# A change to a kernel

A Trainium2 kernel in Tile. Each change is traced through the code before it is run; then its result is given, and at the end why.

## The inputs

From the reference program:

~~~python
kernel_name = 'mk_gnn_preln_d1_gnn_r16_5f8bbf'
~~~

The reference program's inputs, by name, type and shape:

~~~text
x: float32 [6250, 256]
src: int32 [100000]
dst: int32 [100000]
L0_gnn_W1_self: float32 [256, 512]
L0_gnn_W1_neigh: float32 [256, 512]
L0_gnn_b1: float32 [512]
L0_gnn_W2_pool: float32 [512, 512]
L0_gnn_b2_pool: float32 [512]
L0_gnn_W2_self: float32 [512, 512]
L0_gnn_W2_neigh: float32 [512, 512]
L0_gnn_b2: float32 [512]
L0_gnn_W3_neigh: float32 [512, 512]
L0_gnn_b3: float32 [512]
L0_gnn_W4_self: float32 [512, 512]
L0_gnn_W4_neigh: float32 [512, 512]
L0_gnn_b4: float32 [512]
L0_gnn_W_fc: float32 [512, 256]
L0_gnn_b_fc: float32 [256]
~~~

## The kernel

This version passes the check below. Parts that the changes do not touch are left out, as marked.

~~~python
import math
from contextlib import ExitStack, nullcontext
import concourse.bass as bass
import concourse.tile as tile
from concourse import mybir
from concourse.masks import make_identity
from concourse._compat import with_exitstack
F32 = mybir.dt.float32
BF16 = mybir.dt.bfloat16
F16 = mybir.dt.float16
F8 = mybir.dt.float8e4
F32R = mybir.dt.float32r
# ... lines 13 to 16 left out
PSUM = bass.MemoryType.PSUM
DRAM = bass.MemoryType.DRAM
P = 128
EPS = 1e-5
PAD = 8191
G = 4
# ... lines 23 to 29 stand in the diff
EARLY_AT = 310
def _edges_below(n, E, N):
# ... lines 32 to 64 left out
):
    nc = tc.nc
    N, FI = x.shape
    E = src.shape[0]
    FH = W1_self.shape[1]
    FO = W_fc.shape[1]
    NT = (N + P - 1) // P
    NFULL = N // P
    NREM = N - NFULL * P
    NP = NT * P
    T = (E + P - 1) // P
    EP = T * P
    KI = FI // P
    KH = FH // P
    LG = 7
# ... lines 80 to 90 left out
    JC = g_of[HUB[0]][0] * G // P
# ... lines 92 to 96 left out
    for d in range(NT):
        m, s = _edges_below(d * P, E, N)
        m1, s1 = _edges_below((d + 1) * P, E, N)
        lo, hi = max(0.0, m - s) if d else 0.0, m1 + s1
        bl = [b for b in range(NB) if offs[b + 1] > lo and (offs[b] < hi or b == 0)]
        if d == NT - 1 and NB - 1 not in bl:
# ... lines 103 to 114 stand in the diff
    nrow = 0
    for w0, w1_ in ((0, NW1), (NW1, NW)):
        for k in range(k_of[w0]):
# ... lines 118 to 122 left out
        nrow += -nrow % P
    RB = nrow // P
# ... lines 125 to 131 stand in the diff
    tab_a = dram.tile([H4, P, NT, P // 2], BF16, name="tab_a")
    xq = dram.tile([NP, FO], F32, name="xq")
# ... lines 134 to 143 left out
    stash_k = dram.tile([P, 3, RB * P], F32, name="stash_k")
# ... lines 145 to 163 left out
    ident_b = const.tile([P, P], BF16, name="ident_b")
    nc.vector.tensor_copy(ident_b, ident)
    ident_r = const.tile([P, P], F32R, name="ident_r")
# ... lines 167 to 171 left out
    iota_b = const.tile([P, P], BF16, name="iota_bf")
    nc.gpsimd.iota(iota_b, pattern=[[1, P]], base=0, channel_multiplier=0,
                   allow_small_or_imprecise_dtypes=True)
    iota_w = const.tile([P, NT * WIN], F16, name="iota_w")
    nc.gpsimd.iota(iota_w, pattern=[[1, NT * WIN]], base=0, channel_multiplier=0,
                   allow_small_or_imprecise_dtypes=True)
    pidx = const.tile([P, 1], F32, name="pidxf")
    nc.gpsimd.iota(pidx, pattern=[[0, 1]], base=0, channel_multiplier=1,
                   allow_small_or_imprecise_dtypes=True)
    one = const.tile([P, 1], F32, name="onef")
    nc.vector.memset(one, 1.0)
    root = const.tile([P, 1], F32, name="root")
    nc.scalar.activation(root, one, AF.Sqrt)
# ... lines 185 to 191 stand in the diff
    npair = sum(g1 - g0 + 1 for g0, g1 in g_of)
    M = const.tile([P, npair], F32, name="M")
    m_at = []
    at = 0
# ... lines 196 to 205 left out
    def bank(pool, tag, name, shape=None, bufs=None):
        t = pool.tile([P, FH], F32, tag=one_tag.get(id(pool), tag), name=name, **({"bufs": bufs} if bufs else {}))
        if shape is None:
            return t
        n = math.prod(shape)
# ... lines 211 to 217 stand in the diff
            nc.scalar.dma_start(wl, w[m * P : (m + 1) * P, :])
            wT = wp.tile([P, k_n, P], F32, name="wT", bufs=1)
            pt = bank(pst, "pt", "pt_w", (k_n, P))
            for k in range(k_n):
                nc.tensor.transpose(pt[:, k, :], wl[:, k * P : (k + 1) * P], ident)
            for _ in range(lag):
                yield
            nc.scalar.copy(wT, pt)
            pm = bank(psm, "pm", "pm_w", (rhs.shape[2],))
            for k in range(k_n):
                nc.tensor.matmul(pm, wT[:, k, :], rhs[:, k, :],
# ... lines 229 to 235 stand in the diff
        for k in range(KH):
            nc.tensor.matmul(pm, b[:, k : k + 1].to_broadcast([P, P]), rhs[:, k, :],
# ... lines 238 to 256 left out
    def halves(v, F, put):
        hi, lo = put[:, :F], put[:, F:]
        nc.scalar.copy(hi, v)
        nc.vector.tensor_sub(lo, v, hi.bitcast(F32))
    def merged(*lists):
        keyed = [((i + 1.0) / len(l), n, i, f) for n, l in enumerate(lists)
                 for i, f in enumerate(l)]
        return [f for _, _, _, f in sorted(keyed, key=lambda v: v[:3])]
# ... lines 265 to 285 stand in the diff
                    if k == 0:
                        hold[0] = bank(psb, "pb", "pb", (NT * WIN,))
                    nc.tensor.matmul(hold[0], hots[0], hots[1], start=(k == 0),
                                     stop=(k == k_of[w] - 1))
                    if k == k_of[w] - 1:
# ... lines 291 to 295 left out
                        if w % WT == WT - 1:
# ... lines 297 to 324 stand in the diff
                    held["pb"] = bank(psb, "pb", "pb", (2 * NT, WIN2))
                pb = held["pb"]
# ... lines 327 to 329 left out
                def copy(pb=pb):
                    c = (v - 1) * WIN2
                    nc.scalar.copy(
                        A[:, :, c : c + 2 * WIN2].rearrange("p s (i c) -> p i s c", c=WIN2),
                        pb.rearrange("p (i s) c -> p i s c", s=NT), saturate=True)
                    if v == WT2 - 1:
# ... lines 336 to 342 stand in the diff
                if i == 1:
                    for f in copies[:2]:
                        f()
                    del copies[:2]
                    copies.insert(0, copy)
                    if v == WT2 - 1:
# ... lines 349 to 355 stand in the diff
            self.work, self.hot_at = [], []
            self.done = 0
            self.hot = 0
            self.passed = 0
            self.add(work)
        def add(self, work):
            for w in work:
                if isinstance(w, tuple) and w[0]:
                    self.hot_at.append(len(self.work))
                elif not isinstance(w, tuple):
                    w = (None, w)
                self.work.append(w)
        def left(self):
            return len(self.work) - self.done
        def rest(self):
            at = set(self.hot_at[: self.hot])
            return [(None if i in at else w[0], w[1])
                    for i, w in enumerate(self.work) if i >= self.done]
        def advance(self, to):
            while self.done < min(to, len(self.work)):
                if self.work[self.done][0]:
                    self.passed += 1
                while self.hot < min(self.passed + self.look, len(self.hot_at)):
                    self.work[self.hot_at[self.hot]][0]()
                    self.hot += 1
                self.work[self.done][1]()
                self.done += 1
    ended = []
# ... lines 384 to 392 stand in the diff
        hot = {}
        pair = []
# ... lines 395 to 406 stand in the diff
        for j in range(j0, j0 + ahead):
            one_hot(j)
        for g in range(g_of[h][0], NG):
            pg = bank(psg, "pg", "pg", (2 * F if wide else F + counts,))
            n = min(G, T - g * G)
            for k in range(n):
                j = g * G + k
                X = ring[:, j % deep, :]
                gather(j)
                if j + ahead < T:
# ... lines 417 to 423 stand in the diff
                        start=(k == 0 and part == 2), stop=(k == n - 1 and part == 1),
# ... lines 425 to 428 left out
                at = j - j0 + 1
                if at > wait:
                    hub.advance(before + math.ceil((len(hub.work) - before) * (at - wait)
                                                   / (T - j0 - wait - rest)))
# ... lines 433 to 442 left out
            for d in range(h, NT):
# ... lines 444 to 447 left out
                for half in (pg[:, :F], pg[:, F:]) if wide else (pg,):
                    if d not in acc:
                        acc[d] = pool.tile([P, F + counts], F32, name="acc", bufs=3)
# ... lines 451 to 459 left out
        for t in [t for t, _ in pair] + list(todo):
# ... lines 461 to 467 stand in the diff
                hold[0] = bank(psd, "pd", "pd", (2 * F if wide else F + extra,))
            a = block(s)
# ... lines 470 to 476 stand in the diff
                if s == own:
                    nc.tensor.matmul(hold[0], ident_r if s in halved else ident_b,
                                     z[:, part * F : (part + 1) * F], start=first, stop=False)
                nc.tensor.matmul(hold[0][:, : F + c], a, z[:, part * F : (part + 1) * F + c],
                                 start=(first and s != own),
                                 stop=(s == ss[-1] and part == order[-1]))
            if s == ss[-1]:
                done(hold[0])
        return [lambda s=s: run(s) for s in ss]
    G2 = 2
    upto2 = ctx.enter_context(ExitStack())
    ahead = upto2.enter_context(tc.tile_pool(name="ahead", bufs=1, side="right"))
    xpool = upto2.enter_context(tc.tile_pool(name="xrows", bufs=3, side="right"))
# ... lines 490 to 503 left out
    def segments():
# ... lines 505 to 519 left out
        for b, tb in enumerate(BLOCKS):
# ... lines 521 to 532 left out
            nc.vector.tensor_add(fixI[:, b : b + 1], flen, pidx)
# ... lines 534 to 544 stand in the diff
    Wb = w1pool.tile([P, KI, FH], F32, name="Wb")
# ... lines 546 to 554 stand in the diff
    part0 = 8
    made = Hub(build(0, As[0], (sk1, mk1, 0), bpool, psb1, part0))
    with ExitStack() as pro:
        pst = pro.enter_context(tc.tile_pool(name="pst0", bufs=3, space=PSUM))
        psm = pro.enter_context(tc.tile_pool(name="psm0", bufs=3, space=PSUM))
        ep = pro.enter_context(tc.tile_pool(name="turn", bufs=1))
        lp = pro.enter_context(tc.tile_pool(name="fln", bufs=2))
        xts = []
        groups = [(i0, min(3, NT - i0)) for i0 in range(0, NT, 3)]
        def load_x(g):
            i0, n = groups[g]
            xt = lp.tile([P, 3, FI], F32, name="xt", bufs=5)[:, :n, :]
# ... lines 567 to 583 left out
        rS = ep.tile([P, JR - JC, P], I32, name="rS")
        nc.scalar.dma_start(rS, sflat[JC * P * P : EX].rearrange("(c p e) -> p c e", p=P, e=P))
# ... lines 586 to 592 stand in the diff
            for c in range(LG):
                nc.vector.bn_stats(sts[c], xts[g][:, c, :])
                if c == 0:
# ... lines 596 to 602 stand in the diff
            nc.scalar.activation(sd, sd, AF.Sqrt)
            norms[g] = mv, sd
# ... lines 605 to 609 left out
        def scaled(g):
            i0, LG = groups[g]
            xt = xts[g]
            mv, rs = norms.pop(g)
            nb = lp.tile([P, 3], F32, name="nb", bufs=3)[:, :LG]
            nc.vector.scalar_tensor_tensor(nb, mv[:, :, 0], -1.0, rs, op0=ALU.mult, op1=ALU.mult)
# ... lines 616 to 635 stand in the diff
        nc.vector.memset(later, float(T))
        for r, w0, n, k in spans:
            nc.gpsimd.iota(win_of[:, r : r + n], pattern=[[1, n]], base=w0,
                           channel_multiplier=0, allow_small_or_imprecise_dtypes=True)
# ... lines 640 to 646 left out
        def select(c):
            nc.vector.tensor_scalar(sel[c], win_of[:, sel_at[c] : sel_at[c] + sel[c].shape[1]],
                                    float(-c * P), pidx, op0=ALU.add, op1=ALU.is_equal)
        ones_b = ep.tile([P, 1], BF16, name="ones_b")
# ... lines 651 to 657 stand in the diff
                           channel_multiplier=wn, allow_small_or_imprecise_dtypes=True)
        cF = ep.tile([P, NC], F32, name="cF")
# ... lines 660 to 671 left out
        within = ep.tile([P, NC], F32, name="within")
# ... lines 673 to 706 left out
        def check_room():
# ... lines 708 to 724 left out
            nc.vector.tensor_reduce(bad[:1, 1:2], has, AX.X, ALU.max)
        nk = max(RB1, RB * P - RB1)
# ... lines 727 to 734 stand in the diff
            for flat in (dflat, sflat):
# ... lines 736 to 741 left out
        def window_turn(b):
# ... lines 743 to 746 left out
            pt = bank(pst, "pt", "pt_r", (2, P))
            for i in range(2):
# ... lines 749 to 755 stand in the diff
            nc.scalar.copy(mk[:, c], pt[:, 1, :])
        def window_keys(sk, mk, win):
            c = slice(0, sk.shape[1])
            nc.vector.tensor_copy(skI[:, c], mk[:, c])
            nc.vector.tensor_single_scalar(skI[:, c], skI[:, c], P - 1, op=ALU.bitwise_and)
            nc.vector.tensor_copy(sk[:, c], skI[:, c])
            nc.vector.tensor_sub(mk[:, c], mk[:, c], sk[:, c])
            nc.vector.scalar_tensor_tensor(mk[:, c], mk[:, c], float(win) / P, dw[:, c],
                                           op0=ALU.mult, op1=ALU.add)
            nc.vector.tensor_scalar(dw[:, c], dw[:, c], float(win), 1024.0, op0=ALU.is_ge,
                                    op1=ALU.mult)
            nc.vector.tensor_add(mk[:, c], mk[:, c], dw[:, c])
            nc.vector.tensor_scalar(sk[:, c], sk[:, c], -1.0, None, op0=ALU.mult)
# ... lines 769 to 821 left out
        def tail_checks(pool):
            wrong = pool.tile([P, JR, P], BF16, name="wrongf", bufs=1)
            for c in range(JR):
                nc.vector.tensor_tensor(wrong[:, c, :], rD[:, c, :], rN[:, c, :], op=ALU.is_gt)
                yield 1
            nc.vector.tensor_reduce(bad[:, 0:1], wrong, AX.XY, ALU.max)
            yield 1
            far = wrong[:, : JR - JC, :]
            for c in range(JR - JC):
                nc.vector.tensor_tensor(
                    far[:, c, :].rearrange("p (g k) -> p g k", k=G),
                    d3[:, c, :].rearrange("p (g k) -> p g k", k=G),
                    dB[:, c * P // G : (c + 1) * P // G, None].to_broadcast([P, P // G, G]),
                    op=ALU.subtract,
                )
                yield 1
            nc.vector.tensor_scalar(dT, dT, float(NP), None, op0=ALU.is_lt)
            yield 1
            lo = g_of[H1][0] * G - JC * P
            for c in range(JR - JC):
                nc.vector.scalar_tensor_tensor(far[:, c, :], far[:, c, :], float(P), d3[:, c, :],
                                               op0=ALU.is_ge, op1=ALU.mult)
                yield 1
            nc.vector.tensor_reduce(bad[:, 2:3], far.rearrange("p c e -> p (c e)")[:, lo:],
                                    AX.X, ALU.max)
            yield 1
        w2p = ep.tile([P, KH, FH], F32, name="w2pf")
        b1c = ep.tile([P, KH], F32, name="b1c")
        b2p = ep.tile([P, FH], F32, name="b2pf")
        def later_loads():
            for t, v in ((w2p, W2_pool.rearrange("(k p) f -> p k f", p=P)),
                         (b1c, b1.rearrange("(k p) -> p k", p=P)),
                         (b2p, b2_pool.rearrange("(o f) -> o f", o=1).to_broadcast([P, FH]))):
                tc.keep_in_program_order(nc.scalar.dma_start(t, v))
# ... lines 856 to 863 stand in the diff
        W1 = RB1 // P
        def rows_of_dst(g):
# ... lines 866 to 904 left out
                check_room()
# ... lines 906 to 914 stand in the diff
            stats(0)
# ... lines 916 to 925 left out
            for g in range(len(groups)):
# ... lines 927 to 944 stand in the diff
    with ExitStack() as on:
        pst = on.enter_context(tc.tile_pool(name="pst1", bufs=1, space=PSUM))
        psm = on.enter_context(tc.tile_pool(name="psm1", bufs=1, space=PSUM))
        psg = on.enter_context(tc.tile_pool(name="psg1", bufs=2, space=PSUM))
# ... lines 949 to 965 stand in the diff
                yield 1
                yield 1
                ph = bank(psm, "pm", "pm_o")
                for k in range(KI):
                    nc.tensor.matmul(ph, t[:, k, :], Wa[:, k, :], start=(k == 0),
                                     stop=(k == KI - 1))
                    yield 1
                own1[d] = wk.tile([P, FH], F32, name=f"own{d}", bufs=1)
                nc.vector.tensor_add(own1[d], ph, crow)
                yield 1
                yield 1
        def done1(d, acc):
            r = rmean[:, d : d + 1]
            nc.vector.tensor_copy(deg[:, d : d + 1], acc[:, FI : FI + 1])
# ... lines 980 to 987 left out
            yield 1
            yield 1
# ... lines 990 to 1000 stand in the diff
            nc.scalar.copy(th[:, h0:, :], pt[:, h0:, :])
            nc.sync.dma_start(tab_t[d][:, h0 * P :].rearrange("p (k n) -> p k n", n=P),
# ... lines 1003 to 1007 left out
            ph = bank(psm, "pm", "pm_hp")
# ... lines 1009 to 1014 left out
            with behind(ended):
                for k in range(KI):
                    nc.tensor.matmul(ph, th[:, KI + k, :], Wb[:, k, :], start=bool(h0 and k == 0),
                                     stop=(k == KI - 1))
            hp = wk.tile([P, FH], F32, name="hpf")
            nc.vector.tensor_add(hp, ph, own1[d] if h0 else crow)
            nc.scalar.activation(hp, hp, AF.Relu)
# ... lines 1022 to 1037 stand in the diff
            return pool.tile([P, w], dt, name="nr%d" % next(names), bufs=1)
        names = iter(range(99))
# ... lines 1040 to 1043 left out
        nc.gpsimd.iota(diff, pattern=[[1, P]], base=0, channel_multiplier=-1,
                       allow_small_or_imprecise_dtypes=True)
# ... lines 1046 to 1125 left out
    span3 = upto3.enter_context(tc.tile_pool(name="span3", bufs=1))
# ... lines 1127 to 1139 left out
    KEPT = EARLY[0]
# ... lines 1141 to 1143 left out
    with tc.tile_pool(name="fl2c", bufs=1) as ck, ExitStack() as late:
        pst = psm = late.enter_context(tc.tile_pool(name="pst2", bufs=3, space=PSUM))
        one_tag[id(pst)] = "pw"
        psd = late.enter_context(tc.tile_pool(name="psd2", bufs=2, space=PSUM))
        psb = late.enter_context(tc.tile_pool(name="psb2", bufs=2, space=PSUM))
        psr = late.enter_context(tc.tile_pool(name="psr2", bufs=1, space=PSUM))
        usA = ck.tile([P, KI, FH], F32, name="usA")
        usB = ck.tile([P, KI, FH], F32, name="usB")
        un = ck.tile([P, KH, FH], F32, name="unf")
        skR = ck.tile([P, RB * P - RB1], F32, name="skR")
        mkR = ck.tile([P, RB * P - RB1], F32, name="mkR")
# ... lines 1155 to 1158 left out
        xmore = late.enter_context(tc.tile_pool(name="xrows2", bufs=3))
# ... lines 1160 to 1175 left out
        def products2(wp):
# ... lines 1177 to 1180 left out
            bfc = load_row(wp, b_fc, FO, "bfcf")
            B4, V, us = (weights[:, i * KH * FH : (i + 1) * KH * FH].rearrange("p (k f) -> p k f", k=KH)
# ... lines 1183 to 1197 stand in the diff
            yield from bias_rows(psm, b3c, B4, qrow, b2r)
            nc.vector.tensor_add(qrow[:, :FO], qrow[:, :FO], b4r)
        wk = late.enter_context(tc.tile_pool(name="fl2", bufs=2))
# ... lines 1201 to 1426 left out
        def widened(got):
            if 1 not in got:
                got[1] = early_pool[0].tile([P, BATCH, P], F32R, name="aw", bufs=4)
                nc.scalar.copy(got[1], got[0])
# ... lines 1431 to 1454 left out
        todo = []
# ... lines 1456 to 1461 left out
        copies = []
        first = [w for d in range(H1, H4)
                 for w in build_narrow(d, (skR, mkR, RB1), npool, psb, copies)]
        hub = Hub(first, 12)
# ... lines 1466 to 1474 left out
        at = 0
        for b in reversed(range(NB)):
# ... lines 1477 to 1479 left out
            for s0 in range(0, tb, G2):
                X = (xmore if at // G2 % 2 else xpool).tile([P, G2, FH], F32, name="X2")
                for k in range(G2):
# ... lines 1483 to 1509 left out
                    if at == MADE_AT:
# ... lines 1511 to 1515 left out
                        split_pool.append(
                            top.enter_context(tc.tile_pool(name="split3", bufs=1)))
# ... lines 1518 to 1575 left out
        wide = {}
        most_wide = max([s1 - s0 for _, s0, s1 in chunks if widen(s0)])
        def widened(i):
            if i < len(chunks) and widen(chunks[i][1]):
                n = chunks[i][2] - chunks[i][1]
                wide[i] = wide_pool.tile([P, most_wide, P], F32R, name="af", bufs=ahead + 2)
                nc.scalar.copy(wide[i][:, :n, :], got[i][:, :n, :])
# ... lines 1583 to 1602 left out
    with ExitStack() as on:
        psd = on.enter_context(tc.tile_pool(name="psd3", bufs=2, space=PSUM))
        psg = on.enter_context(tc.tile_pool(name="psg3", bufs=3, space=PSUM))
        psm = on.enter_context(tc.tile_pool(name="psm3", bufs=2, space=PSUM))
# ... lines 1607 to 1612 left out
        for s0, s1 in z4_kept:
            zt = zk.tile([P, s1 - s0, 2 * FO], F32R, name=f"zt{s0}", bufs=1)
            Z4.update({s: zt[:, s - s0, :] for s in range(s0, s1)})
        with tc.tile_pool(name="fl3", bufs=2) as wk:
# ... lines 1617 to 1665 left out
            sums(wk, psg, tab_r, FH, srcE, keyE, jb, H3, done3, 11, Hub(work), wait=14, todo=todo,
# ... lines 1667 to 1669 left out
        with tc.tile_pool(name="fl4", bufs=2) as wk:
# ... lines 1671 to 1711 left out
            sums(wk, psg, tab_s, FO, srcE, keyE, jb, H4, done4, 14, hub, wait=4, todo=todo,
# ... lines 1713 to 1738 left out
    N, FI = x.shape
    E = src.shape[0]
    FH = W1_self.shape[1]
    FO = W_fc.shape[1]
    NT = (N + P - 1) // P
# ... lines 1744 to 1750 left out
    KI = FI // P
    KH = FH // P
    LG = 7
    assert NT % LG == 0 and FO == FI and 2 * FO == FH and 0 < ELAST <= T
    KEY_BITS = PAD_DST.bit_length()
    const = ctx.enter_context(tc.tile_pool(name="const", bufs=1))
    dram = ctx.enter_context(tc.tile_pool(name="dram", bufs=1, space=DRAM))
    pst = ctx.enter_context(tc.tile_pool(name="pst", bufs=2, space=PSUM))
    psm = ctx.enter_context(tc.tile_pool(name="psm", bufs=4, space=PSUM))
# ... lines 1760 to 1777 left out
    nc.gpsimd.iota(diff, pattern=[[1, P]], base=0, channel_multiplier=-1,
                   allow_small_or_imprecise_dtypes=True)
    before = const.tile([P, P], F32, name="before")
    nc.vector.tensor_scalar(before, diff, 0.0, None, op0=ALU.is_gt)
    pidx = const.tile([P, 1], F32, name="pidx")
    nc.gpsimd.iota(pidx, pattern=[[0, 1]], base=0, channel_multiplier=1,
                   allow_small_or_imprecise_dtypes=True)
# ... lines 1785 to 1816 left out
        pw = psh.tile([P, 1], F32, tag="ph", name="pw")
        nc.tensor.matmul(pw, ones, nwrong, start=True, stop=True)
        passF = ep.tile([P, 1], F32, name="passF")
        nc.vector.tensor_scalar(passF, pw, 1.0, float(KEY_BITS), op0=ALU.min, op1=ALU.mult)
# ... lines 1821 to 1836 left out
                pp = psh.tile([P, 2], F32, tag="ph", name="pp")
# ... lines 1838 to 1881 left out
        part = ep.tile([P, T], I32, name="part")
# ... lines 1883 to 1894 left out
        rows = pst.tile([P, 2, P], F32, tag="pt", name="rows")
# ... lines 1896 to 1933 left out
    w2p = load_w(wbig, W2_pool, KH, FH, "w2p")
    us = wbig.tile([P, KH, FH], F32, name="us")
# ... lines 1936 to 1938 left out
    hpool = gather1.enter_context(tc.tile_pool(name="hp", bufs=2))
    with tc.tile_pool(name="ln", bufs=3) as lp:
        for g in range(NT // LG):
            xt = lp.tile([P, LG, FI], F32, name="xt")
# ... lines 1943 to 1976 left out
    def aggregate(xp, table, run, F, G, op, beside=None):
# ... lines 1978 to 1980 left out
            X = xp.tile([P, G, F], F32, name="X")
# ... lines 1982 to 2008 left out
            pc = psm.tile([P, F], F32, tag="pm", name="pc")
# ... lines 2010 to 2012 left out
                pt = pst.tile([P, F], F32, tag="pt", name="ptc")
# ... lines 2014 to 2035 left out
    def total(pool, run, i, F, bufs=6):
# ... lines 2037 to 2046 left out
        pt = pst.tile([P, k, P], F32, tag="pt", name="pt_" + name)
# ... lines 2048 to 2058 left out
                    pt = pst.tile([P, 4, P], F32, tag="pt", name="pt_h0")
# ... lines 2060 to 2063 left out
                    pm = psm.tile([P, 4, P], F32, tag="pm", name="pm_self")
# ... lines 2065 to 2080 left out
            def product(w, rhs, put):
                for m in range(KH):
                    wl = wp.tile([P, FH], F32, name="wl", bufs=3)
                    nc.scalar.dma_start(wl, w[m * P : (m + 1) * P, :])
                    wT = wp.tile([P, KH, P], F32, name="wT", bufs=2)
                    pt = pst.tile([P, KH, P], F32, tag="pt", name="pt_w")
                    for k in range(KH):
                        nc.tensor.transpose(pt[:, k, :], wl[:, k * P : (k + 1) * P], ident)
                    nc.scalar.copy(wT, pt)
                    f = rhs.shape[2]
                    pm = psm.tile([P, f], F32, tag="pm", name="pm_w")
                    for k in range(KH):
                        nc.tensor.matmul(pm, wT[:, k, :], rhs[:, k, :],
                                         start=(k == 0), stop=(k == KH - 1))
                    nc.scalar.copy(put[:, m, :], pm)
# ... lines 2096 to 2101 left out
            pq = psm.tile([P, FH], F32, tag="pm", name="pq")
            bias_rows(pq, b3c, B4)
            nc.scalar.copy(qrow, pq)
            pb = psm.tile([P, FO], F32, tag="pm", name="pb")
# ... lines 2106 to 2111 left out
            pv = psm.tile([P, FH], F32, tag="pm", name="pv")
# ... lines 2113 to 2116 left out
    HB = 8
    hist = psh.tile([P, NT], F32, tag="ph", name="hist")
# ... lines 2119 to 2133 left out
    iota_b = const.tile([P, P], BF16, name="iota_b")
    nc.gpsimd.iota(iota_b, pattern=[[1, P]], base=0, channel_multiplier=0,
                   allow_small_or_imprecise_dtypes=True)
# ... lines 2137 to 2144 left out
            ps = psh.tile([P, NT], F32, tag="ph", name="ps")
# ... lines 2146 to 2187 left out
            pm = psm.tile([P, KH, P], F32, tag="pm", name="pm_h1")
# ... lines 2189 to 2194 left out
            ph = psm.tile([P, FH], F32, tag="pm", name="pm_hp")
# ... lines 2196 to 2198 left out
            hp = wk.tile([P, FH], F32, name="hp", bufs=3)
# ... lines 2200 to 2203 left out
        pm = psm.tile([P, FH], F32, tag="pm", name="pm_ps")
# ... lines 2205 to 2214 left out
            pm = psm.tile([P, FH], F32, tag="pm", name="pm_pr")
# ... lines 2216 to 2264 left out
    shape = inputs["x"].shape
# ... lines 2266 to 2270 left out
~~~

## The check

Each version is built for the chip and then run in the instruction-level simulator with its race detector on. The run must end, and the outputs must be finite and agree with the reference within bounds. A version can fail by a data race, a semaphore race, a deadlock, NaN or inf, wrong values, a read of memory that it has not written, or a refusal by the build. The simulator fills memory that was never written with NaN and refuses most reads of bytes that still belong to an earlier tile. Tile gives a tile its slot at its first write; tiles of one tag take their slots in the order in which the code first writes them, while other ready work may be reordered; a deadlock over slots is found when the kernel is built.

## Change 1, to the kernel above

~~~diff
--- before.py
+++ after.py
@@ -23,7 +23,9 @@
 BLOCKS = (52, 100, 220, 180, 130, 100)
 Z_SIGMA = 5.0
 WIN, WIN2 = 8, 4
-HUB = (8, 20, 22)
+HUB = (12, 20, 22)
+WIDE_BUILT = 8
+UP = float(2 ** 20)
 EARLY = (8, 40)
 MADE_AT = 64
 FIRST_AT = 112
@@ -103,12 +105,13 @@
             bl.append(NB - 1)
         b_of.append((bl[0], bl[-1]))
     H1, H3, H4 = HUB
+    HB = WIDE_BUILT
     WT, WT2 = P // WIN, P // WIN2
-    NW1 = WT * H1
-    NW = NW1 + WT2 * (H4 - H1)
+    NW1 = WT * HB
+    NW = NW1 + WT2 * (H4 - HB)
     NC = 5
-    assert H1 <= H3 <= H4 and NW1 == P and NW + 1 <= NC * P
-    first_of = [w * WIN if w < NW1 else H1 * P + (w - NW1) * WIN2 for w in range(NW + 1)]
+    assert HB <= H1 <= H3 <= H4 and NW1 == P and NW + 1 <= NC * P
+    first_of = [w * WIN if w < NW1 else HB * P + (w - NW1) * WIN2 for w in range(NW + 1)]
     k_of = [math.ceil(_edges_between(lo, hi, E, N) / P) for lo, hi in zip(first_of, first_of[1:])]
     assert all(p >= q for p, q in zip(k_of[:NW1], k_of[1:NW1])) and set(k_of[NW1:]) == {1}
     row_of, spans = {}, []
@@ -125,7 +128,7 @@
     assert EX >= E + k_of[0] * P + P
     const = ctx.enter_context(tc.tile_pool(name="fconst", bufs=1))
     dram = ctx.enter_context(tc.tile_pool(name="fdram", bufs=1, space=DRAM))
-    tab_h = dram.tile([NP, 3 * FI + 4], BF16, name="tab_h")
+    tab_h = dram.tile([NP, FI + FI // 2 + 2], F32, name="tab_h")
     tab_t = dram.tile([NT, P, FH], F32, name="tab_t")
     tab_r = dram.tile([NP, 3 * FH], BF16, name="tab_r")
     tab_s = dram.tile([NP, 2 * FO], F32, name="tab_s")
@@ -185,7 +188,7 @@
     first_p = const.tile([P, P], F32, name="first_p")
     nc.vector.tensor_scalar(first_p, pidx.to_broadcast([P, P]), 0.0, None, op0=ALU.is_equal)
     LOOKS = ((0, 13), (13, 25), (25, 37), (37, NT))
-    most = const.tile([P, NW1 + len(LOOKS) * (H4 - H1)], F32, name="most")
+    most = const.tile([P, NW1 + len(LOOKS) * (H4 - HB)], F32, name="most")
     less = const.tile([P, 1], F32, name="less")
     nc.vector.memset(less, -15.0)
     lim = const.tile([1, 4, NT], F32, name="lim")
@@ -211,7 +214,7 @@
         if len(shape) == 1:
             return t[:, :n]
         return t[:, :n].rearrange("p (a b) -> p a b", b=shape[1])
-    def product(wp, pst, psm, w, rhs, put, lag=0):
+    def product(wp, pst, psm, w, rhs, put, lag=0, scale=None):
         k_n = w.shape[1] // P
         for m in range(w.shape[0] // P):
             wl = wp.tile([P, k_n * P], F32, name="wl", bufs=2)
@@ -229,7 +232,10 @@
                                  start=(k == 0), stop=(k == k_n - 1))
             for _ in range(lag):
                 yield
-            nc.scalar.copy(put[:, m, :], pm)
+            if scale is None:
+                nc.scalar.copy(put[:, m, :], pm)
+            else:
+                nc.scalar.activation(put[:, m, :], pm, AF.Copy, scale=scale)
             yield
     def bias_rows(psm, b, rhs, put, *more):
         pm = bank(psm, "pm", "pm_b", (rhs.shape[2],))
@@ -265,21 +271,36 @@
     def build(d, A, keys, pool, psb, shared=None):
         sk, mk, r0 = keys
         work = []
+        total = sum(k_of[d * WT : (d + 1) * WT])
+        four = {}
         for w in range(d * WT, (d + 1) * WT):
             hold = {}
             for k in range(k_of[w]):
                 r = row_of[w, k] - r0
                 hots = {}
                 def hot(r=r, hots=hots, i=len(work)):
-                    hots[0] = pool.tile([P, P], BF16, name="hs", bufs=LOOK + 3)
-                    if shared is not None and i >= shared and i % 2:
+                    if shared is None:
+                        if i % 4 == 0:
+                            four["ht"] = pool.tile([P, 4, P], BF16, name="ht4", bufs=2)
+                            four["hs"] = pool.tile([P, 4, P], BF16, name="hs4", bufs=4)
+                        nc.scalar.activation(four["ht"][:, i % 4, :], iota_b, AF.Abs,
+                                             bias=sk[:, r : r + 1])
+                        hots[0] = four["hs"][:, i % 4, :]
+                        if i % 4 == 3 or i == total - 1:
+                            n = i % 4 + 1
+                            nc.scalar.activation(four["hs"][:, :n, :], four["ht"][:, :n, :],
+                                                 AF.Relu, bias=one, scale=-1.0)
+                    elif i >= shared and i % 2:
+                        hots[0] = pool.tile([P, P], BF16, name="hs", bufs=LOOK + 3)
                         nc.vector.tensor_scalar(hots[0], iota_b, sk[:, r : r + 1], 0.0,
                                                 op0=ALU.add, op1=ALU.is_equal)
                     else:
+                        hots[0] = pool.tile([P, P], BF16, name="hs", bufs=LOOK + 3)
                         t = pool.tile([P, P], BF16, name="ht", bufs=3)
                         nc.scalar.activation(t, iota_b, AF.Abs, bias=sk[:, r : r + 1])
                         nc.scalar.activation(hots[0], t, AF.Relu, bias=one, scale=-1.0)
-                    hots[1] = pool.tile([P, NT * WIN], BF16, name="hm", bufs=LOOK + 3)
+                    hots[1] = pool.tile([P, NT * WIN], BF16, name="hm",
+                                        bufs=(LOOK1 if shared is None else LOOK) + 3)
                     nc.vector.tensor_scalar(hots[1], iota_w, mk[:, r : r + 1], None,
                                             op0=ALU.is_equal)
                 def run(k=k, w=w, hots=hots, hold=hold):
@@ -297,28 +318,31 @@
                             nc.sync.dma_start(tab_a[d], A.bitcast(BF16))
                 work.append((hot, run))
         return work
-    def build_narrow(d, keys, pool, psb, copies):
+    def build_narrow(d, keys, pool, psb, copies, A_of=None):
         sk, mk, r0 = keys
         work = []
         held = {}
         for v in range(WT2):
-            r = row_of[NW1 + (d - H1) * WT2 + v, 0] - r0
+            r = row_of[NW1 + (d - HB) * WT2 + v, 0] - r0
             def hot(r=r, v=v):
                 i = v % 4
                 if i == 0:
-                    held["ht"] = pool.tile([P, 4, P], BF16, name="ht", bufs=2)
+                    held["ht"] = pool.tile([P, 4, P], BF16, name="ht4", bufs=2)
                 nc.scalar.activation(held["ht"][:, i, :], iota_b, AF.Abs, bias=sk[:, r : r + 1])
-                hm = pool.tile([P, NT * WIN2], BF16, name="hm", bufs=16)
+                if A_of is None:
+                    hm = pool.tile([P, NT * WIN2], BF16, name="hm", bufs=16)
+                else:
+                    hm = pool.tile([P, NT * WIN], BF16, name="hm", bufs=LOOK1 + 3)[:, : NT * WIN2]
                 nc.vector.tensor_scalar(hm, iota_w[:, : NT * WIN2], mk[:, r : r + 1], None,
                                         op0=ALU.is_equal)
                 held["hm", v] = hm
                 if i == 3:
-                    hs = pool.tile([P, 4, P], BF16, name="hs", bufs=5)
+                    hs = pool.tile([P, 4, P], BF16, name="hs4", bufs=5 if A_of is None else 4)
                     nc.scalar.activation(hs, held["ht"], AF.Relu, bias=one, scale=-1.0)
                     held["hs", v // 4] = hs
             def run(v=v):
                 if v == 0:
-                    held["A"] = pool.tile([P, NT, P], F8, name="A", bufs=2)
+                    held["A"] = pool.tile([P, NT, P], F8, name="A", bufs=2) if A_of is None else A_of
                 A = held["A"]
                 i = v % 2
                 if i == 0:
@@ -336,7 +360,7 @@
                         nc.scalar.dma_start(tab_a[d], A.bitcast(BF16))
                 def look(n):
                     s0, s1 = LOOKS[n]
-                    at = NW1 + len(LOOKS) * (d - H1) + n
+                    at = NW1 + len(LOOKS) * (d - HB) + n
                     many = pool.tile([P, 13, P], F8, name="many", bufs=1)
                     nc.scalar.activation(many[:, : s1 - s0, :], A[:, s0:s1, :], AF.Relu,
                                          bias=less, accum_out=most[:, at : at + 1], saturate=False)
@@ -349,7 +373,7 @@
                         copies.extend(lambda n=n: look(n) for n in range(len(LOOKS)))
             work.append((hot, run))
         return work
-    LOOK = 4
+    LOOK, LOOK1 = 4, 6
     class Hub:
         def __init__(self, work=(), look=LOOK):
             self.look = look
@@ -384,9 +408,10 @@
     def behind(ins):
         return tc.issue_after(ins[0].ins) if ins else nullcontext()
     def sums(pool, psg, table, F, srcT, keyT, jb, h, done, deep, hub, wait=0, counts=0, todo=None, rest=0,
-             wide=False, aside=()):
+             wide=False, aside=(), paired=False):
         W = 3 * F + (counts and counts + 1)
-        ring = (pool.tile([P, deep, 2 * F], F32R, name="ring", bufs=1) if wide else
+        exact = wide or paired
+        ring = (pool.tile([P, deep, table.shape[1]], F32R, name="ring", bufs=1) if exact else
                 pool.tile([P, deep, W], BF16, name="ring", bufs=1))
         acc = {}
         ahead = 6
@@ -395,12 +420,12 @@
         before = hub.done
         j0 = g_of[h][0] * G
         def one_hot(j):
-            hot[j] = pool.tile([P, P], F32R if wide else BF16, name="hot", bufs=ahead + 4)
+            hot[j] = pool.tile([P, P], F32R if exact else BF16, name="hot", bufs=ahead + 4)
             nc.vector.tensor_scalar(hot[j], iota_b, keyT[:, j - jb : j - jb + 1], None,
                                     op0=ALU.is_equal)
         def gather(j):
             nc.gpsimd.indirect_dma_start(
-                out=ring[:, j % deep, :].bitcast(F32) if wide else ring[:, j % deep, :],
+                out=ring[:, j % deep, :].bitcast(F32) if exact else ring[:, j % deep, :],
                 out_offset=None, in_=table,
                 in_offset=bass.IndirectOffsetOnAxis(ap=srcT[:, j - jb : j - jb + 1], axis=0),
             )
@@ -417,7 +442,13 @@
                     one_hot(j + ahead)
                 if wide:
                     nc.tensor.matmul(pg, hot[j], X, start=(k == 0), stop=(k == n - 1))
-                for part in () if wide else (2, 0, 1):
+                if paired:
+                    nc.tensor.matmul(pg[:, : F + counts], hot[j].bitcast(BF16)[:, 1::2],
+                                     X.bitcast(F16)[:, 2 * F : 3 * F + counts],
+                                     start=(k == 0), stop=False)
+                    mm = nc.tensor.matmul(pg[:, :F], hot[j], X[:, :F], start=False,
+                                          stop=(k == n - 1))
+                for part in () if exact else (2, 0, 1):
                     c = counts if part == 2 else 0
                     mm = nc.tensor.matmul(
                         pg[:, : F + c], hot[j], X[:, part * F : (part + 1) * F + c],
@@ -461,7 +492,7 @@
             for _ in t:
                 pass
         del todo[:]
-    def dense(ss, block, rows, F, psd, done, extra=0, wide=False, own=None, halved=()):
+    def dense(ss, block, rows, F, psd, done, extra=0, wide=False, own=None, halved=(), paired=False):
         hold = {}
         def run(s):
             if s == ss[0]:
@@ -470,7 +501,11 @@
             z = rows(s)
             if wide:
                 nc.tensor.matmul(hold[0], a, z, start=(s == ss[0]), stop=(s == ss[-1]))
-            order = () if wide else (1, 0) if s in halved else (2, 0, 1)
+            if paired:
+                nc.tensor.matmul(hold[0][:, : F + extra], a[1], z[1][:, : F + extra],
+                                 start=(s == ss[0]), stop=False)
+                nc.tensor.matmul(hold[0][:, :F], a[0], z[0], start=False, stop=(s == ss[-1]))
+            order = () if wide or paired else (1, 0) if s in halved else (2, 0, 1)
             for part in order:
                 c = extra if part == 2 else 0
                 first = s == ss[0] and part == order[0]
@@ -534,11 +569,12 @@
             yield 1
     layer1 = ctx.enter_context(ExitStack())
     zpool = layer1.enter_context(tc.tile_pool(name="zpool", bufs=1))
-    Z1 = zpool.tile([P, NT, 3 * FI + 4], BF16, name="Z1")
-    nc.gpsimd.memset(Z1[:, :, 3 * FI :], 1.0)
-    nc.gpsimd.iota(Z1[:, :, 3 * FI + 1], pattern=[[1, NT]], base=0, channel_multiplier=0,
+    Z1h = zpool.tile([P, NT, FI], F32R, name="Z1h")
+    Z1l = zpool.tile([P, NT, FI + 4], F16, name="Z1l")
+    nc.gpsimd.memset(Z1l[:, :, FI:], 1.0)
+    nc.gpsimd.iota(Z1l[:, :, FI + 1], pattern=[[1, NT]], base=0, channel_multiplier=0,
                    allow_small_or_imprecise_dtypes=True)
-    nc.gpsimd.iota(Z1[:, :, 3 * FI + 2], pattern=[[0, NT]], base=0, channel_multiplier=1,
+    nc.gpsimd.iota(Z1l[:, :, FI + 2], pattern=[[0, NT]], base=0, channel_multiplier=1,
                    allow_small_or_imprecise_dtypes=True)
     w1pool = layer1.enter_context(tc.tile_pool(name="w1", bufs=1))
     Wa = w1pool.tile([P, KI, FH], F32, name="Wa")
@@ -546,9 +582,11 @@
     crow = w1pool.tile([P, FH], F32, name="crow")
     srcT = w1pool.tile([P, (JR - JC) * P], I32, name="srcT")
     keyT = w1pool.tile([P, (JR - JC) * P], F32, name="keyT")
-    RB1 = -(-(max(row_of[w, k] for w in range(WT * H1) for k in range(k_of[w])) + 1) // P) * P
+    RB1 = -(-(max(row_of[w, k] for w in range(NW1) for k in range(k_of[w])) + 1) // P) * P
     sk1 = w1pool.tile([P, RB1], F32, name="sk1")
     mk1 = w1pool.tile([P, RB1], F32, name="mk1")
+    skR1 = w1pool.tile([P, RB * P - RB1], F32, name="skf")
+    mkR1 = w1pool.tile([P, RB * P - RB1], F32, name="mkf")
     bpool = layer1.enter_context(tc.tile_pool(name="build1", bufs=1))
     psb1 = layer1.enter_context(tc.tile_pool(name="psb1", bufs=2, space=PSUM))
     As = [bpool.tile([P, NT, P], F8, name="A0", bufs=1)]
@@ -586,7 +624,7 @@
         for g in range(3, 5):
             load_x(g)
         norms = {}
-        def stats(g, within=lambda: None, late=lambda: None):
+        def stats(g, within=lambda: None):
             i0, LG = groups[g]
             mv = lp.tile([P, 3, 2], F32, name="mv", bufs=3)[:, :LG, :]
             sts = [lp.tile([P, 6], F32, name="st", bufs=4) for _ in range(LG)]
@@ -596,7 +634,6 @@
                     within()
                 else:
                     nc.vector.bn_aggr(mv[:, c - 1, :], sts[c - 1])
-            late()
             nc.vector.bn_aggr(mv[:, LG - 1, :], sts[LG - 1])
             sd = lp.tile([P, 3], F32, name="sd", bufs=3)[:, :LG]
             nc.vector.tensor_scalar(sd, mv[:, :, 1], EPS, None, op0=ALU.add)
@@ -616,20 +653,15 @@
             for c in range(LG):
                 nc.scalar.activation(xt[:, c, :], xt[:, c, :], AF.Relu,
                                      bias=nb[:, c : c + 1], scale=rs[:, c : c + 1])
-            nc.scalar.copy(Z1[:, i0 : i0 + LG, :FI], xt)
-        def middle(g):
+            nc.scalar.activation(Z1h[:, i0 : i0 + LG, :], xt, AF.Copy, scale=UP)
+        def lower(g):
             i0, LG = groups[g]
-            nc.vector.tensor_sub(xts[g], xts[g], Z1[:, i0 : i0 + LG, :FI])
-            tc.keep_in_program_order(
-                nc.gpsimd.tensor_copy(Z1[:, i0 : i0 + LG, FI : 2 * FI], xts[g]))
-        def lowest(g):
-            i0, LG = groups[g]
-            nc.vector.tensor_sub(Z1[:, i0 : i0 + LG, 2 * FI : 3 * FI], xts[g],
-                                 Z1[:, i0 : i0 + LG, FI : 2 * FI])
-            nc.sync.dma_start(
-                tab_h[i0 * P : (i0 + LG) * P, :].rearrange("(c p) f -> p c f", p=P),
-                Z1[:, i0 : i0 + LG, :],
-            )
+            rows = tab_h[i0 * P : (i0 + LG) * P, :]
+            hi, lo = Z1h[:, i0 : i0 + LG, :], Z1l[:, i0 : i0 + LG, :]
+            nc.vector.scalar_tensor_tensor(lo[:, :, :FI], xts[g], UP, hi.bitcast(F32),
+                                           op0=ALU.mult, op1=ALU.subtract)
+            nc.sync.dma_start(rows[:, :FI].rearrange("(c p) f -> p c f", p=P), hi.bitcast(F32))
+            nc.sync.dma_start(rows[:, FI:].rearrange("(c p) f -> p c f", p=P), lo.bitcast(F32))
         win_of = ep.tile([P, RB * P], F16, name="win_of")
         nc.vector.memset(win_of, -1.0)
         later = ep.tile([1, RB * P], F16, name="later")
@@ -651,7 +683,7 @@
         nc.vector.memset(ones_b, 1.0)
         iota_n = ep.tile([P, NC * P], F16, name="iota_n")
         SN = ep.tile([P, NC, 2], F32, name="SN")
-        for c0, c1, wn, n0 in ((0, 1, WIN, 0), (1, NC, WIN2, H1 * P)):
+        for c0, c1, wn, n0 in ((0, 1, WIN, 0), (1, NC, WIN2, HB * P)):
             nc.gpsimd.iota(iota_n[:, c0 * P : c1 * P], pattern=[[wn, (c1 - c0) * P]], base=n0,
                            channel_multiplier=0, allow_small_or_imprecise_dtypes=True)
             nc.gpsimd.iota(SN[:, c0:c1, 1], pattern=[[wn * P, c1 - c0]], base=n0,
@@ -727,8 +759,6 @@
         skI = sel[1].bitcast(I32)
         assert sel[1].shape[1] >= nk
         dw = sel[2]
-        skR = ep.tile([P, RB * P - RB1], F32, name="skf")
-        mkR = ep.tile([P, RB * P - RB1], F32, name="mkf")
         wrows, turned = {}, {}
         def window_gathers(b):
             got = wrows[b] = []
@@ -749,7 +779,7 @@
                 nc.tensor.transpose(pt[:, i, :], f[:, i, :], ident)
             turned[b] = pt
         def window_put(b):
-            mk, pt = mk1 if b < RB1 // P else mkR, turned.pop(b)
+            mk, pt = mk1 if b < RB1 // P else mkR1, turned.pop(b)
             r = b * P if b < RB1 // P else b * P - RB1
             c = slice(r, r + P)
             nc.scalar.copy(dw[:, c], pt[:, 0, :])
@@ -856,8 +886,8 @@
             tc.keep_in_program_order(nc.sync.dma_start(
                 rN, dflat[1 : EX + 1].rearrange("(c p e) -> p c e", p=P, e=P)))
         def products1():
-            yield from product(ep, pst, psm, W1_self, w2p, Wa, 1)
-            yield from product(ep, pst, psm, W1_neigh, w2p, Wb, 1)
+            yield from product(ep, pst, psm, W1_self, w2p, Wa, 1, 1.0 / UP)
+            yield from product(ep, pst, psm, W1_neigh, w2p, Wb, 1, 1.0 / UP)
             yield from bias_rows(psm, b1c, w2p, crow, b2p)
         steps = products1()
         pas = {}
@@ -906,9 +936,9 @@
             elif g == 14:
                 tile_ofs()
             elif g == 15:
-                window_keys(skR, mkR, WIN2)
-                nc.sync.dma_start(stash_k[:, 0, RB1:], skR)
-                nc.sync.dma_start(stash_k[:, 1, RB1:], mkR)
+                window_keys(skR1, mkR1, WIN2)
+                nc.sync.dma_start(stash_k[:, 0, RB1:], skR1)
+                nc.sync.dma_start(stash_k[:, 1, RB1:], mkR1)
             if g >= 13:
                 made.advance(made.done + 2)
         with tc.manual_schedule(engines={mybir.EngineType.DVE}):
@@ -927,18 +957,15 @@
                 if g + 1 < len(groups):
                     inverse(g + 1)
                 if g + 2 < len(groups):
-                    stats(g + 2, lambda: scaled(g + 1), lambda: lowest(g - 1) if g else None)
-                else:
-                    if g + 1 < len(groups):
-                        scaled(g + 1)
-                    lowest(g - 1)
+                    stats(g + 2, lambda: scaled(g + 1))
+                elif g + 1 < len(groups):
+                    scaled(g + 1)
                 if g + 5 - 1 < len(groups) and g:
                     load_x(g + 5 - 1)
-                middle(g)
+                lower(g)
                 if g >= 3:
                     next(steps, None)
                 rows_of_dst(g)
-            lowest(len(groups) - 1)
             for _ in steps:
                 pass
             tail_keys()
@@ -949,17 +976,18 @@
         psd = on.enter_context(tc.tile_pool(name="psd1", bufs=2, space=PSUM))
         wk = on.enter_context(tc.tile_pool(name="fl1", bufs=2))
         def h0_row(s):
-            return Z1[:, s, :]
+            return Z1h[:, s, :], Z1l[:, s, :]
+        def turn_h0(pt, d):
+            for k in range(KI):
+                c = slice(k * P, (k + 1) * P)
+                nc.tensor.matmul(pt[:, k, :], Z1h[:, d, c], ident_r, start=True, stop=False)
+                nc.tensor.matmul(pt[:, k, :], Z1l[:, d, c], ident_b, start=False, stop=True)
         AHEAD = NT - 12
         own1 = {}
         def own_ahead():
             for d in range(AHEAD, NT):
                 pt = bank(pst, "pt", "pt_o", (2 * KI, P))
-                for k in range(KI):
-                    for part in range(3):
-                        c = part * FI + k * P
-                        nc.tensor.matmul(pt[:, k, :], Z1[:, d, c : c + P], ident_b,
-                                         start=(part == 0), stop=(part == 2))
+                turn_h0(pt, d)
                 t = wk.tile([P, KI, P], F32, name="tho", bufs=1)
                 nc.scalar.copy(t, pt[:, :KI, :])
                 nc.sync.dma_start(tab_t[d][:, : KI * P].rearrange("p (k n) -> p k n", n=P), t)
@@ -990,11 +1018,7 @@
             pt = bank(pst, "pt", "pt_m", (2 * KI, P))
             h0 = KI if d >= AHEAD else 0
             if not h0:
-                for k in range(KI):
-                    for part in range(3):
-                        c = part * FI + k * P
-                        nc.tensor.matmul(pt[:, k, :], Z1[:, d, c : c + P], ident_b,
-                                         start=(part == 0), stop=(part == 2))
+                turn_h0(pt, d)
             for k in range(KI):
                 nc.tensor.transpose(pt[:, KI + k, :], m1[:, k * P : (k + 1) * P], ident)
             th = wk.tile([P, 2 * KI, P], F32, name="th")
@@ -1022,16 +1046,39 @@
             nc.sync.dma_start(tab_p[d * P : (d + 1) * P, :], hp)
         todo = []
         As.append(wk.tile([P, NT, P], F8, name="A1", bufs=1))
-        builds = [None] + [build(d, As[d % 2], (sk1, mk1, 0), bpool, psb1) for d in range(1, H1)]
-        denses = [dense(range(NT), lambda s, A=As[d % 2]: A[:, s, :], h0_row, FI, psd,
-                        lambda acc, d=d: todo.append(done1(d, acc)), extra=3)
+        copies = []
+        def drain():
+            while copies:
+                copies.pop(0)()
+        builds = [None] + [build(d, As[d % 2], (sk1, mk1, 0), wk, psb1) if d < HB else
+                           build_narrow(d, (skR1, mkR1, RB1), wk, psb1, copies, As[d % 2])
+                           + [drain] for d in range(1, H1)]
+        pieces = [(d, s0) for d in range(H1) for s0 in range(0, NT, LG)]
+        wide = {}
+        def widened(i):
+            if i < len(pieces):
+                d, s0 = pieces[i]
+                wide[i] = wk.tile([P, LG, P], F32R, name="af", bufs=3)
+                nc.scalar.copy(wide[i], As[d % 2][:, s0 : s0 + LG, :])
+        def block1(d, s):
+            i = pieces.index((d, s - s % LG))
+            if i == 0 and s == 0:
+                widened(0)
+            if s % LG == (4 if s > NT - LG else 0):
+                widened(i + 1)
+            return wide[i][:, s % LG, :], As[d % 2][:, s, :]
+        denses = [dense(range(NT), lambda s, d=d: block1(d, s), h0_row, FI, psd,
+                        lambda acc, d=d: todo.append(done1(d, acc)), extra=3, paired=True)
                   for d in range(H1)]
         work = []
         for d in range(H1):
-            work += merged(denses[d], builds[d + 1]) if d + 1 < H1 else denses[d]
-        hub = Hub(made.rest() + work)
+            if d + 1 < H1:
+                work += merged(denses[d][:-5], builds[d + 1]) + denses[d][-5:]
+            else:
+                work += denses[d]
+        hub = Hub(made.rest() + work, LOOK1)
         sums(wk, psg, tab_h, FI, srcT, keyT, JC * P, H1, done1, 14, hub, counts=3, todo=todo, rest=24,
-             aside=[own_ahead(), tail_checks(wk), segments()])
+             paired=True, aside=[own_ahead(), tail_checks(wk), segments()])
     layer1.close()
     def node_rows(pool, psm):
         def t(w=NT, dt=F32):
@@ -1183,15 +1230,15 @@
                          for i in range(3))
             b4r = wp.tile([P, FO], F32, name="b4rf")
             b1r, b2r = (weights[:, (3 * KH + i) * FH : (3 * KH + i + 1) * FH] for i in range(2))
-            def prod(w, rhs, put):
-                return product(wp, pst, psm, w, rhs, put)
+            def prod(w, rhs, put, scale=None):
+                return product(wp, pst, psm, w, rhs, put, scale=scale)
             yield from prod(W4_self, wfc, B4[:, :, :FO])
             yield from prod(W4_neigh, wfc, B4[:, :, FO:])
             yield from prod(W3_neigh, B4, V)
             yield from prod(W2_neigh, V, un)
             yield from prod(W2_self, V, us)
-            yield from prod(W1_self, us, usA)
-            yield from prod(W1_neigh, us, usB)
+            yield from prod(W1_self, us, usA, 1.0 / UP)
+            yield from prod(W1_neigh, us, usB, 1.0 / UP)
             yield from bias_rows(psm, b1c, us, b1r)
             yield from bias_rows(psm, b2c, V, b2r, b1r)
             yield from bias_rows(psm, b4c, wfc, b4r, bfc)
~~~

### Trace

1. Hunks in order.
- `HUB` (12, 20, 22); new `WIDE_BUILT = 8`, `UP = 2**20`.
- `HB` replaces `H1` in `NW1`, `NW`, `first_of`, `most`, `RB1`, `iota_n`.
- `tab_h` becomes F32, `FI + FI // 2 + 2` columns.
- `product` gains `scale`.
- `build`: tags `ht4` (2), `hs4` (4), `hm` (`LOOK1 + 3`) when `shared is None`; Relu once per four items.
- `build_narrow`: `A_of`, tags `ht4`, `hs4`, `hm`; `LOOK1 = 6`.
- `sums`, `dense`: `paired` matmuls into `pg`, `pd`; F32R `ring`.
- `Z1` becomes `Z1h` (F32R) and `Z1l` (F16); `skR1`, `mkR1` move to `w1pool`.
- `middle`, `lowest` become `lower`; `late` goes.
- `turn_h0` writes bank `pt`.
- `builds` for d = 8..11 are narrow into `As`; `af` (3 slots), `block1`, `[:-5]` merge.
- `usA`, `usB`, `Wa`, `Wb` scaled by `1.0 / UP`.

2. Sizes. `LG = 7`, `LOOKS` of at most 13 ending at `NT`, and `BLOCKS` summing to 782 point to NT = 49. A bank of `[P, FH]` F32 with `2 * FO == FH` points to FH = 512, FI = 256, KI = 2. WT = 16, WT2 = 32, NW1 = 128, NW = 128 + 32·14 = 576, as before; 577 ≤ 640. `pieces` has 12·7 = 84 entries.

3. Row layout. A `tab_h` row is 256 + 128 + 2 = 386 words. `hi` fills words 0..255; `lo.bitcast(F32)` turns 260 F16 into 130 words, 256..385. In `sums`, `X.bitcast(F16)[:, 2 * F : 3 * F + counts]` is halves 512..770: `lo` 0..255 plus columns FI..FI+2, which are the 1.0, the tile index and the partition index. Column FI+3 is written by `memset(Z1l[:, :, FI:], 1.0)`, so the DMA reads no unwritten half. Indices up to 127 are exact in F16.

4. Does `lo` fit F16? `lo = xt·2^20 − hi`. A normalised row of 256 stays below 16, so `hi` is below 2^24. The residue is `hi` times the F32R rounding step; for 11 or more kept bits it is under 2^13, below 65504. The Trainium skill does not say how many bits F32R keeps. The scale is a power of two and is undone in the four `1.0 / UP` products that meet `th` and `tab_t`; counts come from the unscaled 1.0 column. Lines 980 to 987 of `done1` are left out.

5. Operands. `hot[j].bitcast(BF16)[:, 1::2]` takes the upper half of each word: 0x3F80 for 1.0, 0 for 0.0, a correct one-hot, read with an element step inside the partition. The new pairings are BF16×F16 (`sums`, `turn_h0`), F8×F16 (`dense`) and F32R×F32R (`sums`, `turn_h0`, `dense`). The Trainium skill does not say whether mixed narrow dtypes are refused. Both DMAs in `lower` are F32 to F32, so no cast is asked of the sync queue; the gather writes `ring` through `.bitcast(F32)` from an F32 table.

6. PSUM groups. The Trainium skill, "PSUM — Partial Sum Buffer", states that a starting matmul clears the written-bits of the bank and that later ones add where set. In `sums`, k = 0 starts on columns 0..258, the F32R matmul adds on 0..255: one group. `dense` does the same at `ss[0]`. In `turn_h0`, k = 0 finishes both matmuls before k = 1 starts; data of k = 0 stays in place and nothing adds to it again.

7. Does a `run` in `build` read `hs4` before its Relu? `advance` issues hots up to `passed + look` before the run. For item i, `passed` = i+1, so hots through i+6 are issued; the group's Relu is at i+3 at most, or at `total - 1`. `four` is per build, `i` restarts at 0, and hots are issued in list order. Closed by `LOOK1 = 6`.

8. Slots. `hm`: items i..i+6 are live, 7 of 9. `hs4`: seven items can span a short last group: tail of one group, a one-item group, then two groups, at most 4 of 4. The new `hm` request reuses the slot of item i−3, whose matmul precedes it. Narrow `hm` in `wk` has the same shape and `bufs=9`; `ht4` is 2 and `hs4` is 4 in both builders. Build 0 keeps `hs`, `ht`, `hm` (7) in `bpool`. No cycle shows.

9. Narrow copies. `copy` for a pair is inserted at i = 1 and runs two runs later; `pb` has 2 slots in `psb1`, shape 98·4 = 392 words. After v = 31 the last `copy` and four `look`s wait in `copies`; `drain` is the last item of the build. Sixteen copies of 8 columns cover all 128 columns of `A`.

10. Does `widened` read the next `A` before it is built? `denses[d][:-5]` holds s = 0..43, merged with `builds[d + 1]`; all keys are at most 1.0, so the whole build, `drain` included, is issued before s = 44. The test `s > NT - LG` is s > 42. At s = 42: remainder 0, target 0, so `widened(i + 1)` fires with i = 7d+6, which is piece (d+1, 0). The intended trigger at s = 46 (remainder 4) fires as well. So `nc.scalar.copy(wide[i], As[(d+1) % 2][:, 0:7, :])` is issued at s = 42, key 43/44 ≈ 0.977.

11. What is written by then? Items with key above 0.977 come later; the last item of every build has key 1.0. In `build` that item is k = `k_of[w] - 1` of the last window, which reaches `if k == k_of[w] - 1:`; the copy itself sits in lines 291 to 295, left out, but `pb` of that window is complete only there, so columns 120..127 of `A` cannot be written earlier. For d = 0 the source is `As[1]`, the fresh tile `A1` in `wk`, first written by build 1. The copy at s = 42 reads all 128 columns of seven blocks, among them columns 120..127 that nothing has written under that name.

12. Consequence. The value is dead: s = 46 overwrites `wide[7]` with a new tile, and s = 42..48 use piece 6. Slots of `af`: piece 6, the dead tile, the second tile, 3 of 3, so no deadlock. For d ≥ 1 the early read sees an older matrix in the same tile, harmless. For d = 0 the bytes of `A1` lie in space that the closed pools `turn` and `fln` most likely held, and the simulator refuses such a read.

13. Remaining places. `skR1`, `mkR1` are written in `window_put` and `window_keys` at g = 15, before layer 1. `lower(g)` follows `scaled(g)`, issued one trip earlier; `load_x(g + 4)` takes the slot of g−1, whose `lower` is already issued. Layer 2 builds d = 12..21, and `most` columns for 8..11 are written by `look` in layer 1. `Z1h` plus `Z1l` take 50176 + 25480 = 75656 bytes, equal to 49·772·2 before. `ring` stays 14·1544 bytes. `wk` grows by about 10.5 KiB for `af`, 6 KiB for `ht4`/`hs4`, 7 KiB for `hm`; the total cannot be formed. Users of `H1` in later layers are left out.

14. Weighing. A build refusal over space or mixed dtypes would come first but is not shown by any printed line. The read at s = 42, d = 0 of the unwritten last columns of `A1` happens on every schedule, since it precedes the write in program order. The forecast is a refused read of memory not yet written, with a pass as the alternative.

Verdict before the run: it reads memory that it has not written, or goes out of bounds (chance of passing: 30 in 100).

### Result

The version was refused by the build.

~~~text
ValueError: Not enough space for pool "fl1" with 97.25 kb per partition, max_allocated=0 in MemoryType.SB. There was 66.46875 kb per partition left
  Pool allocated at kernel.py:977
  line 2315, in kernel: kernel_body(tc, *args)
~~~

## Trying a fix

The message says that pool `fl1`, which is `wk` of layer 1, asks for 97.25 kb per partition where 66.46875 are left: 30.78 too many. At NT = 49 and FH = 512 the printed tiles include `ring` at 21.1, twelve `own` tiles at 24, `A1` at 6.1, and, new with the change, `af` at 10.5, `hs4` and `ht4` at 6, `hm` at 7 and `many` at 1.6; `hot` doubles to 5. `skR1` and `mkR1` also take space below this pool. A repair must free 31 kb without enlarging the pools under the prologue. `bpool` already holds seven `hm` slots of that shape, `af` needs two once its trigger is right, and the rest comes from `own` and `ring`, which only run ahead. The trigger at s = 42, which trace step 10 found, is mended too.

~~~diff
--- before.py
+++ after.py
@@ -300,6 +300,5 @@
                         nc.scalar.activation(t, iota_b, AF.Abs, bias=sk[:, r : r + 1])
                         nc.scalar.activation(hots[0], t, AF.Relu, bias=one, scale=-1.0)
-                    hots[1] = pool.tile([P, NT * WIN], BF16, name="hm",
-                                        bufs=(LOOK1 if shared is None else LOOK) + 3)
+                    hots[1] = bpool.tile([P, NT * WIN], BF16, name="hm", bufs=LOOK + 3)
                     nc.vector.tensor_scalar(hots[1], iota_w, mk[:, r : r + 1], None,
                                             op0=ALU.is_equal)
@@ -333,5 +332,5 @@
                     hm = pool.tile([P, NT * WIN2], BF16, name="hm", bufs=16)
                 else:
-                    hm = pool.tile([P, NT * WIN], BF16, name="hm", bufs=LOOK1 + 3)[:, : NT * WIN2]
+                    hm = bpool.tile([P, NT * WIN], BF16, name="hm", bufs=LOOK + 3)[:, : NT * WIN2]
                 nc.vector.tensor_scalar(hm, iota_w[:, : NT * WIN2], mk[:, r : r + 1], None,
                                         op0=ALU.is_equal)
@@ -983,5 +982,5 @@
                 nc.tensor.matmul(pt[:, k, :], Z1h[:, d, c], ident_r, start=True, stop=False)
                 nc.tensor.matmul(pt[:, k, :], Z1l[:, d, c], ident_b, start=False, stop=True)
-        AHEAD = NT - 12
+        AHEAD = NT - 3
         own1 = {}
         def own_ahead():
@@ -1059,5 +1058,5 @@
             if i < len(pieces):
                 d, s0 = pieces[i]
-                wide[i] = wk.tile([P, LG, P], F32R, name="af", bufs=3)
+                wide[i] = wk.tile([P, LG, P], F32R, name="af", bufs=2)
                 nc.scalar.copy(wide[i], As[d % 2][:, s0 : s0 + LG, :])
         def block1(d, s):
@@ -1065,5 +1064,5 @@
             if i == 0 and s == 0:
                 widened(0)
-            if s % LG == (4 if s > NT - LG else 0):
+            if s % LG == (4 if s >= NT - LG else 0):
                 widened(i + 1)
             return wide[i][:, s % LG, :], As[d % 2][:, s, :]
@@ -1078,5 +1077,5 @@
                 work += denses[d]
         hub = Hub(made.rest() + work, LOOK1)
-        sums(wk, psg, tab_h, FI, srcT, keyT, JC * P, H1, done1, 14, hub, counts=3, todo=todo, rest=24,
+        sums(wk, psg, tab_h, FI, srcT, keyT, JC * P, H1, done1, 12, hub, counts=3, todo=todo, rest=24,
              paired=True, aside=[own_ahead(), tail_checks(wk), segments()])
     layer1.close()
~~~

Nine `own` tiles free 18 kb, one `af` slot 3.5, `hm` 7.0 and two rows of `ring` 3.0: 31.5 kb, so the pool should need about 65.7 of 66.47. Seven `hm` slots just cover items i to i+6, though the start of `hub` asks for more at once and leans on reordering. A later pool, the mixed dtypes of the paired matmuls or the accuracy of the new rows may still show a fault that this refusal hid. Chance of passing: 57 in 100.

The patched version passed the check.

The run confirms that the patched version builds and passes; it was not run on a chip. The patch cures the shortage by moving `hm` to `bpool` and cutting slots. It gives up nine of the twelve early `own` products, two rows of `ring` and one `af` slot. No run tested the `s >= NT - LG` trigger or any other hunk alone. At the start of `hub`, the demand beyond seven `hm` slots remains.

## Why change 1 failed

The rule comes from the message: a pool must fit, with every tag times its `bufs`, in the SBUF that the open pools leave. Before the change `builds` used `bpool`, whose slots build 0 had already paid for, `hot` was BF16 in layer 1, and the narrow keys lay in `turn`, which closes first. The twelve `own` tiles and the 14-deep `ring` fitted only without the growth, with likely under 1 KiB to spare.

On a chip. The build refuses this version, so no program exists and nothing reaches a chip.

The trace in hindsight. Step 13 listed 23.5 KiB of growth and then said "the total cannot be formed". Step 14 added that a refusal "is not shown by any printed line". The first holds for the exact total, since some tiles are left out. The second is false for space, because a partial sum of printed tiles already passes the limit, so the verdict ranked the wrong fault first. Step 13 missed `hot`, `many` and the longer life of `skR1` and `mkR1`.

With the sizes that step 2 inferred, the printed tiles of `wk`, without `wrongf` (its `JR` is left out) and `m1`, add up to 95524 bytes, 93.3 KiB. Open beside it are `Z1h` and `Z1l` 73.9, `Wa`, `Wb` and `crow` 10, the keys likely 4, `bpool` 14, `xrows` 12 and the printed constants about 4. That makes about 211 KiB before `srcT`, `keyT`, `sk1` and `mk1`. The Trainium skill, "SBUF — State Buffer", gives about 208 KiB usable per partition.

The early read of `A1` at s = 42 (steps 10 to 12) follows from the code, but it was not run. The patched version tests `s >= NT - LG` and does not have it.

To carry over. When a change adds tags to a pool, widens a dtype or moves tiles into a longer-lived pool, add up every tag of that pool times its `bufs`, plus all pools open beside it, against usable SBUF. A partial sum that already passes the limit ranks before any fault at run time.
